# A change to a kernel

A Trainium2 kernel in raw Bass. Each change is traced through the code before it is run; then its result is given, and at the end why.

## The inputs

The reference program's inputs, by name, type and shape:

~~~text
x: float32 [8, 256, 512]
ctx_2048: float32 [8, 256, 512]
L0_xattn_Wq: float32 [512, 512]
L0_xattn_bq: float32 [512]
L0_xattn_Wkv: float32 [512, 1024]
L0_xattn_bkv: float32 [1024]
L0_xattn_Wp: float32 [512, 512]
L0_xattn_bp: float32 [512]
L0_ffn_w_gating: float32 [2, 512, 2048]
L0_ffn_w_linear: float32 [2048, 512]
~~~

## The kernel

This version passes the check below. Parts that the changes do not touch are left out, as marked.

~~~python
import concourse.bass as bass
from concourse import mybir
from contextlib import ExitStack
import math
FP32 = mybir.dt.float32
BF16 = mybir.dt.bfloat16
FP16 = mybir.dt.float16
FP8 = mybir.dt.float8e4
U8 = mybir.dt.uint8
U16 = mybir.dt.uint16
I8 = mybir.dt.int8
ALU = mybir.AluOpType
ACT = mybir.ActivationFunctionType
AX_X = mybir.AxisListType.X
P = 128
T = 2048
D = 512
H = 16
HD = D // H
NT = T // P
DC = D // P
F = 2048
BANK = 512
PARTS = 3
GROUP = 4
NG = H // GROUP
STAGES = 2
GROUPS_KEPT = 3
PBUF = 4
HB = H // 2
KEYS = T
PAIRED = (0, 1)
ROUND = 12582912.0
PROB_UNIT = float(2 ** 24)
LN255 = math.log(255.0)
SCALE = float(1.0 / math.sqrt(HD))
EPS = 1e-5
E4M3_SHIFT = float(2 ** 20)
E4M3_LEAST = 24576.0
def wait(eng, sem, value):
    if isinstance(value, int) and value <= 0:
        return
    eng.wait_ge(sem, value)
def carry(eng, passed):
    eng.sem_inc(passed, 1)
def projections(nc, x2, xT_d, cT_d, A_Wq, A_bq, A_Wkv, A_bkv, keep):
    k3T, vint, vscale, vout, qint, stats, ident, identb, qrep = keep
    QUAD = 4
    NQ = NT // QUAD
    ctx = ExitStack()
    with ctx:
        sb = lambda name, shape, dt: ctx.enter_context(nc.sbuf_tensor(name, shape, dt))
        pb = lambda name: ctx.enter_context(nc.psum_tensor(name, [P, BANK], FP32))
        sem = lambda name: ctx.enter_context(nc.semaphore(name))
        Wkv = sb("Wkv", [P, DC, 2 * D], FP32)
        Wq = sb("Wq", [P, DC, D], FP32)
        cols = sb("cols", [P, 2, DC, QUAD * P], FP32)
        x_in = sb("x_in", [P, 2, D], FP32)
        bk = sb("bk", [P, D], FP32)
        bv = sb("bv", [P, D], FP32)
        bq = sb("bq", [P, D], FP32)
        kf = sb("kf", [P, 2, H, HD], FP32)
        qf = sb("qf", [P, 2, H, HD], FP32)
        Vf = sb("Vf", [P, NT, D], FP32)
        vmax = sb("vmax", [P, D], FP32)
        vquad = sb("vquad", [P, D], FP32)
        krep = sb("krep", [P, 2, H, P // HD, HD], BF16)
        bn = sb("bn", [P, 2, 6], FP32)
        mv = sb("mv", [P, NT, 2], FP32)
        std = sb("std", [P, NT], FP32)
        rstd = sb("rstd", [P, NT], FP32)
        kmax = sb("kmax", [P, H], FP32)
        kscale = sb("kscale", [P, H], FP32)
# ... lines 74 to 78 left out
        vdiag = kf[:, 0, :, :].rearrange("p h d -> p (h d)").rearrange("p (c t) -> p c t", c=DC)
        wmean = qf[:, 0, :, :].rearrange("p h d -> p (h d)")
        row = bk
        ps_k = [pb(f"ps_k{i}") for i in range(2)]
# ... lines 83 to 92 left out
        s_bn, s_mv, s_var, s_std, s_rstd = (sem("bn_done"), sem("mean_var"), sem("variance_eps"), sem("std_done"),
                                            sem("rstd_done"))
        s_kf, s_kmax, s_kscale, s_krecip = sem("k_biased"), sem("k_max"), sem("k_scale"), sem("k_recip")
        s_kdiv, s_kround, s_kval = sem("k_divided"), sem("k_rounded"), sem("k_value")
        s_khi, s_krest, s_kmid, s_klo = sem("k_hi"), sem("k_rest"), sem("k_mid"), sem("k_lo")
        s_k3T = [sem(f"k_transposed{i}") for i in range(2)]
        s_kpad = sem("k_padding")
        s_vf, s_vmax, s_vquad = sem("v_biased"), sem("v_max"), sem("v_quad_max")
        s_qf, s_qmax, s_qscale, s_qrecip = sem("q_biased"), sem("q_max"), sem("q_scale"), sem("q_recip")
        s_qdiv, s_qint = sem("q_divided"), sem("q_rounded")
        s_ident0, s_ident, s_ones, s_bq = sem("ident_zero"), sem("ident_ready"), sem("ones_ready"), sem("bq_scaled")
        s_identb = sem("ident_bf16")
        s_wm_ps, s_wm, s_wc = sem("wq_mean_in_psum"), sem("wq_mean"), sem("wq_centred")
        s_vmT, s_vm4, s_vs, s_vr, s_vdiag, s_vrow, s_row = (sem("vmaxT_in_psum"), sem("vmax_channel"), sem("v_scale"),
                                                            sem("v_recip"), sem("v_diag"), sem("v_recip_row"),
                                                            sem("v_recip_row_kept"))
        s_vdiv, s_vint, s_vsum = sem("v_divided"), sem("v_rounded"), sem("v_out_scale")
        s_stat, s_qrep0 = sem("q_stats"), sem("first_q_repeated")
        columns = (cT_d.rearrange("(c p) t -> p c t", p=P), xT_d.rearrange("(c p) t -> p c t", p=P))
        def load_weights(eng, c, half, s):
            eng.dma_start(Wkv[:, c, half * D:(half + 1) * D], A_Wkv[c * P:(c + 1) * P, half * D:(half + 1) * D]).then_inc(s, 16)
        with nc.Block() as block:
            @block.sync
            def _(sp):
                def load_columns(G):
                    g = G % NQ
                    if 2 <= G <= NQ + 1:
                        sp.wait_ge(s_v_ps, QUAD * (G - 1))
                    if G > NQ + 1:
                        sp.wait_ge(s_q_ps, QUAD * (G - 1 - NQ))
                    sp.dma_start(cols[:, G % 2, :, :], columns[G // NQ][:, :, g * QUAD * P:(g + 1) * QUAD * P]).then_inc(s_cols[G % 2], 16)
                def load_rows(n):
                    wait(sp, s_bn, n - 1)
                    sp.dma_start(x_in[:, n % 2, :], x2[n * P:(n + 1) * P, :]).then_inc(s_x[n % 2], 16)
                def k_transposes(n):
                    p = n % 2
                    sp.wait_ge(s_kpad, 1)
                    sp.wait_ge(s_klo, n + 1)
                    sp.dma_start_transpose(k3T[:, :, n * P:(n + 1) * P], krep[:, p, :, :, :].rearrange("t h a d -> t (h a d)")).then_inc(s_k3T[p], 16)
                sp.dma_start(cols[:, 0, :, 0:P], columns[0][:, :, 0:P]).then_inc(s_first, 16)
                for c in (1, 3):
                    load_weights(sp, c, 0, s_wk[c])
                for c in (1, 3):
                    load_weights(sp, c, 1, s_wv[c])
                sp.dma_start(cols[:, 0, :, P:QUAD * P], columns[0][:, :, P:QUAD * P]).then_inc(s_cols[0], 16)
                load_rows(0)
                load_rows(1)
                load_columns(1)
                sp.dma_start(Wq[:, :, :], A_Wq.rearrange("(c p) n -> p c n", p=P)).then_inc(s_wq, 16)
                for n in range(NT):
                    if n % QUAD == 0 and n > 0:
                        load_columns(n // QUAD + 1)
                    if n + 2 < NT:
                        load_rows(n + 2)
                    if n > 0:
                        k_transposes(n - 1)
                load_columns(NQ + 1)
                k_transposes(NT - 1)
                for G in range(NQ + 2, 2 * NQ):
                    load_columns(G)
                for p in range(2):
                    sp.wait_ge(s_k3T[p], 16 * (NT // 2))
            @block.gpsimd
            def _(pool):
                nc.gpsimd.memset(ident[:, :], 0.0).then_inc(s_ident0, 1)
                nc.gpsimd.memset(krep[:, :, :, PARTS, :], 0.0).then_inc(s_kpad, 1)
                pool.wait_ge(s_ident0, 1)
                nc.gpsimd.affine_select(out=ident[:, :], in_=ident[:, :], compare_op=ALU.not_equal, fill=1.0,
                                        base=0, pattern=[[-1, P]], channel_multiplier=1).then_inc(s_ident, 1)
                pool.wait_ge(s_ident, 1)
                nc.gpsimd.tensor_copy(identb[:, :], ident[:, :]).then_inc(s_identb, 1)
                nc.gpsimd.memset(ones[:, :], 1.0).then_inc(s_ones, 1)
                for n in range(NT):
                    p = n % 2
                    pool.wait_ge(s_khi, n + 1)
                    nc.gpsimd.tensor_tensor(kf[:, p, :, :], kf[:, p, :, :], krep[:, p, :, 0, :], ALU.subtract).then_inc(s_krest, 1)
                    if QUAD <= n < QUAD + DC:
                        c = n - QUAD
                        pool.wait_ge(s_wm, 1)
                        nc.gpsimd.tensor_tensor(Wq[:, c, :], Wq[:, c, :], wmean, ALU.subtract).then_inc(s_wc, 1)
                pool.wait_ge(s_qint, 1)
                nc.gpsimd.tensor_copy(qrep[:, :, :, :], qint[:, 0:D].rearrange("p (h d) -> p h d", h=H).unsqueeze(2).broadcast_to(
                    [P, H, PARTS, HD])).then_inc(s_qrep0, 1)
                pool.wait_ge(s_row, 1)
                for n in range(NT):
                    nc.gpsimd.tensor_tensor(Vf[:, n, :], Vf[:, n, :], row[:, :], ALU.mult).then_inc(s_vdiv, 1)
                pool.wait_ge(s_qrep0, 1)
            @block.scalar
            def _(act):
                for c in (0, 2):
                    load_weights(act, c, 0, s_wk[c])
                act.dma_start(bk[:, :], A_bkv[0:D].partition_broadcast(P)).then_inc(s_bk, 16)
                for c in (0, 2):
                    load_weights(act, c, 1, s_wv[c])
                act.dma_start(bv[:, :], A_bkv[D:2 * D].partition_broadcast(P)).then_inc(s_bv, 16)
                act.dma_start(bq[:, :], A_bq.partition_broadcast(P)).then_inc(s_bqin, 16)
                for n in range(NT):
                    p = n % 2
                    act.wait_ge(s_kval, n + 1)
                    wait(act, s_k3T[p], 16 * (n // 2))
                    nc.scalar.copy(krep[:, p, :, 0, :], kf[:, p, :, :]).then_inc(s_khi, 1)
                    act.wait_ge(s_krest, n + 1)
                    nc.scalar.copy(krep[:, p, :, 1, :], kf[:, p, :, :]).then_inc(s_kmid, 1)
                    if n == QUAD - 1:
                        act.wait_ge(s_wm_ps, 1)
                        nc.scalar.activation(wmean, ps_m[:, :], ACT.Copy, scale=1.0 / D).then_inc(s_wm, 1)
                act.wait_ge(s_var, 1)
                nc.scalar.activation(std[:, :], mv[:, :, 1], ACT.Sqrt).then_inc(s_std, 1)
                act.wait_ge(s_vrow, 1)
                act.wait_ge(s_kf, NT)
                nc.scalar.copy(row[:, :], ps_r[:, :]).then_inc(s_row, 1)
            @block.tensor
            def _(pe):
                def token_columns(G, n):
                    if G == 0 and n == 0:
                        pe.wait_ge(s_first, 16)
                    elif G == 0 and n == 1:
                        pe.wait_ge(s_cols[0], 16)
                    elif n % QUAD == 0:
                        pe.wait_ge(s_cols[G % 2], 16 * (G // 2 + 1))
                def product(out, G, n, weights, start, done, first=None):
                    for c in range(DC):
                        if n == 0 and first is not None:
                            pe.wait_ge(first[c], 16)
                        last = nc.tensor.matmul(out[:, :], cols[:, G % 2, c, (n % QUAD) * P:(n % QUAD + 1) * P],
                                                weights[:, c, start:start + D], start=(c == 0), stop=(c == DC - 1))
                    last.then_inc(done, 1)
                for n in range(NT):
                    p = n % 2
                    token_columns(n // QUAD, n)
                    wait(pe, s_kf, n - 1)
                    product(ps_k[p], n // QUAD, n, Wkv, 0, s_k_ps, s_wk)
                    wait(pe, s_vf, n - 1)
                    product(ps_v[p], n // QUAD, n, Wkv, D, s_v_ps, s_wv)
                    if n == 2:
                        pe.wait_ge(s_wq, 16)
                        pe.wait_ge(s_ones, 1)
                        for c in range(DC):
                            last = nc.tensor.matmul(ps_m[:, :], ones[:, :], Wq[:, c, :], start=(c == 0), stop=(c == DC - 1))
                        last.then_inc(s_wm_ps, 1)
                pe.wait_ge(s_wc, DC)
                for n in range(NT):
                    if n == 3:
                        pe.wait_ge(s_vmax, NQ + 1)
                        pe.wait_ge(s_wm, 1)
                        pe.wait_ge(s_ident, 1)
                        for c in range(DC):
                            last = nc.tensor.transpose(ps_m[:, c * P:(c + 1) * P], vmax[:, c * P:(c + 1) * P], ident[:, :])
                        last.then_inc(s_vmT, 1)
                    if n == 5:
                        pe.wait_ge(s_vdiag, DC)
                        for c in range(DC):
                            last = nc.tensor.matmul(ps_r[:, c * P:(c + 1) * P], ones[:, :], vdiag[:, c, :], start=True, stop=True)
                        last.then_inc(s_vrow, 1)
                    G = NQ + n // QUAD
                    token_columns(G, n)
                    wait(pe, s_qf, n - 1)
                    product(ps_q[n % 2], G, n, Wq, 0, s_q_ps)
            @block.vector
            def _(dve):
# ... lines 253 to 258 left out
                def v_largest(g):
                    dve.wait_ge(s_vf, QUAD * (g + 1))
                    wait(dve, s_vmax, g + 1)
                    nc.vector.tensor_reduce(vquad[:, :], Vf[:, QUAD * g:QUAD * (g + 1), :].rearrange("p n d -> p d n"), axis=AX_X,
                                            op=ALU.max, apply_absolute_value=True).then_inc(s_vquad, 1)
                    dve.wait_ge(s_vquad, g + 1)
                    nc.vector.tensor_tensor(vmax[:, :], vmax[:, :], vquad[:, :], ALU.max).then_inc(s_vmax, 1)
# ... lines 266 to 269 left out
                def keys(n):
# ... lines 271 to 275 left out
                    wait(dve, s_klo, n - 1)
                    nc.vector.tensor_tensor(flat(kf, p), ps_k[p][:, :], bk[:, :], ALU.add).then_inc(s_kf, 1)
                    if n > 0:
                        v_biased(n - 1)
                    dve.wait_ge(s_kf, n + 1)
                    nc.vector.tensor_reduce(kmax[:, :], k, axis=AX_X, op=ALU.max,
                                            apply_absolute_value=True).then_inc(s_kmax, 1)
                    dve.wait_ge(s_x[p], 16 * (n // 2 + 1))
                    nc.vector.bn_stats(bn[:, p, :], x_in[:, p, :]).then_inc(s_bn, 1)
# ... lines 285 to 292 left out
                    dve.wait_ge(s_krecip, n + 1)
                    nc.vector.tensor_tensor(k, k, krecip[:, :].unsqueeze(2).broadcast_to([P, H, HD]), ALU.mult).then_inc(s_kdiv, 1)
                    if n % QUAD == 0 and n > 0:
                        v_largest(n // QUAD - 1)
                    dve.wait_ge(s_kdiv, n + 1)
                    nc.vector.tensor_scalar(flat(kf, p), flat(kf, p), ROUND, -ROUND, ALU.add, ALU.add).then_inc(s_kround, 1)
                    dve.wait_ge(s_kround, n + 1)
                    nc.vector.tensor_tensor(k, k, kscale[:, :].unsqueeze(2).broadcast_to([P, H, HD]), ALU.mult).then_inc(s_kval, 1)
                def q_scaled(n):
                    p = n % 2
                    dve.wait_ge(s_q_ps, n + 1)
                    wait(dve, s_qint, n - 1)
                    if n == 0:
                        dve.wait_ge(s_wc, DC)
                    nc.vector.scalar_tensor_tensor(out=flat(qf, p), in0=ps_q[p][:, :], scalar=rstd[:, n:n + 1], in1=bq[:, :],
                                                   op0=ALU.mult, op1=ALU.add).then_inc(s_qf, 1)
                    dve.wait_ge(s_qf, n + 1)
                    nc.vector.tensor_reduce(qmax[:, p, :], qf[:, p, :, :], axis=AX_X, op=ALU.max,
                                            apply_absolute_value=True).then_inc(s_qmax, 1)
                def q_divided(n):
                    p = n % 2
                    dve.wait_ge(s_qrecip, n + 1)
                    nc.vector.tensor_tensor(qf[:, p, :, :], qf[:, p, :, :], stats[:, n, 1, :].unsqueeze(2).broadcast_to([P, H, HD]),
                                            ALU.mult).then_inc(s_qdiv, 1)
                def q_scale(n):
                    dve.wait_ge(s_qmax, n + 1)
                    nc.vector.tensor_scalar(stats[:, n, 0, :], qmax[:, n % 2, :], 1.0 / 127.0, 1e-8, ALU.mult,
                                            ALU.max).then_inc(s_qscale, 1)
                def q_recip(n):
                    dve.wait_ge(s_qscale, n + 1)
                    nc.vector.reciprocal(stats[:, n, 1, :], stats[:, n, 0, :]).then_inc(s_qrecip, 1)
                def q_rounded(n):
                    dve.wait_ge(s_qdiv, n + 1)
                    nc.vector.tensor_scalar(qint[:, n * D:(n + 1) * D], flat(qf, n % 2), ROUND, -ROUND,
                                            ALU.add, ALU.add).then_inc(s_qint, 1)
                def v_scales():
                    dve.wait_ge(s_vmT, 1)
                    nc.vector.tensor_reduce(vm4[:, :], ps_m[:, :].rearrange("p (c t) -> p c t", c=DC),
                                            axis=AX_X, op=ALU.max).then_inc(s_vm4, 1)
                    dve.wait_ge(s_vm4, 1)
                    nc.vector.tensor_scalar(vscale[:, :], vm4[:, :], 1.0 / 127.0, 1e-8, ALU.mult, ALU.max).then_inc(s_vs, 1)
                    dve.wait_ge(s_vs, 1)
                    nc.vector.reciprocal(vr4[:, :], vscale[:, :]).then_inc(s_vr, 1)
                    nc.vector.tensor_scalar(vout[:, :], vscale[:, :], PROB_UNIT, None, ALU.mult).then_inc(s_vsum, 1)
                    dve.wait_ge(s_vr, 1)
                    dve.wait_ge(s_klo, NT)
                    for c in range(DC):
                        nc.vector.tensor_scalar(vdiag[:, c, :], ident[:, :], vr4[:, c:c + 1], None, ALU.mult).then_inc(s_vdiag, 1)
                def v_rounded(g):
                    dve.wait_ge(s_vdiv, QUAD * (g + 1))
                    nc.vector.tensor_scalar(vint[:, QUAD * g:QUAD * (g + 1), :], Vf[:, QUAD * g:QUAD * (g + 1), :], ROUND, -ROUND,
                                            ALU.add, ALU.add).then_inc(s_vint, 1)
                nc.vector.memset(vmax[:, :], 0.0).then_inc(s_vmax, 1)
# ... lines 346 to 361 left out
                for n in range(NT):
                    q_scaled(n)
                    if n > 0:
                        q_divided(n - 1)
                    q_scale(n)
                    if n > 0:
                        q_rounded(n - 1)
                    q_recip(n)
                    if n == 3:
                        v_scales()
                    if n in (9, 11, 13, 14):
                        v_rounded((9, 11, 13, 14).index(n))
                q_divided(NT - 1)
                q_rounded(NT - 1)
                dve.wait_ge(s_qdiv, NT)
                nc.vector.tensor_scalar(stats[:, :, 1, :], stats[:, :, 0, :], -1.0, None, ALU.mult).then_inc(s_stat, 1)
                dve.wait_ge(s_stat, 1)
                dve.wait_ge(s_qint, NT)
                dve.wait_ge(s_vint, NQ)
                dve.wait_ge(s_vsum, 1)
def attention(nc, x2, A_Wp, A_bp, A_wg, A_wl, x1_d, wg_d, wl_d, keep, x1_mv):
    k3T, vint, vscale, vout, qint, stats, ident, identb, qrep = keep
    WN = 2 * NT
    WG = 2 * D * F // P // WN
    WL = F * D // P // WN
    WC = WG + WL
    wg_flat = A_wg.rearrange("a (b r) f -> (a b) (r f)", b=P // 2).rearrange("p (n c) -> n p c", c=WG)
    wgd_flat = wg_d.rearrange("a (b r) f -> (a b) (r f)", b=P // 2).rearrange("p (n c) -> n p c", c=WG)
    wl_flat = A_wl.rearrange("(p r) f -> p (r f)", p=P).rearrange("p (n c) -> n p c", c=WL)
    wld_flat = wl_d.rearrange("(p r) f -> p (r f)", p=P).rearrange("p (n c) -> n p c", c=WL)
    TILES = NT * H
    ctx = ExitStack()
    with ctx:
        sb = lambda name, shape, dt: ctx.enter_context(nc.sbuf_tensor(name, shape, dt))
        sem = lambda name: ctx.enter_context(nc.semaphore(name))
# ... lines 397 to 400 left out
        Wp = sb("Wp", [P, DC, D], FP32)
        bp = sb("bp", [P, D], FP32)
        xres = sb("xres", [P, D], FP32)
        x1 = sb("x1", [P, D], FP32)
        attn = sb("attn", [P, DC, P], FP32)
        attnT = sb("attnT", [P, DC, P], FP32)
        least = sb("least", [P, 2], FP32)
        staged = sb("staged_scores", [P, STAGES, KEYS], FP32)
        floor = sb("floor", [P, 2], FP32)
        zero = sb("zero", [P, 1], FP32)
        log255 = sb("log255", [P, 1], FP32)
        bias = sb("bias", [P, 2], FP32)
        sums = sb("sums", [P, 2, H], FP32)
        rtotal = sb("rtotal", [P, H], FP32)
        bn = sb("bn2", [P, 6], FP32)
        w_out = sb("w_out", [P, WC], BF16)
        w_in = sb("w_in", [P, WC], FP32)
        w_sig = sb("w_sig", [P, WC], FP32)
        ps_most = [ctx.enter_context(nc.psum_tensor(f"scores_most{i}", [P, 3, BANK], FP32)) for i in range(2)]
        ps_last = ctx.enter_context(nc.psum_tensor("scores_last", [P, BANK], FP32))
        pm = ctx.enter_context(nc.psum_tensor("misc", [P, BANK], FP32))
        pq = pm[:, :].bitcast(BF16).rearrange("p (h t) -> p h t", h=HB)
        s_scores = sem("scores_ready")
        s_least, s_floor, s_bias, s_const = sem("row_least"), sem("row_floor"), sem("bias_ready"), sem("constants")
        s_exp = sem("exp_written")
        s_probT = [sem(f"prob_transposed{i}") for i in range(PBUF)]
        s_split = sem("pairs_split")
        halves_out = probT[:, :, :, :, :].rearrange("p g j k q -> p (g j k q)").bitcast(U16).rearrange(
            "p (g j c e q) -> p g j c e q", g=GROUPS_KEPT, j=GROUP, e=2, q=P)
        word_bytes = wordsT[:, :, :, :].rearrange("p b c q -> p (b c q)").bitcast(U8).rearrange(
            "p (b c q e) -> p b c e q", b=2, q=P, e=2)
        s_qrep, s_qT, s_q3T = sem("q_repeated"), sem("q_transposed_in_psum"), sem("q_transposed")
        s_pv, s_attn = sem("pv_in_psum"), sem("attn_copied")
        s_rtotal = sem("softmax_recips")
        s_R, s_attnT = sem("recip_rows_in_psum"), sem("attn_normalised")
        s_proj, s_x1 = sem("projection_in_psum"), sem("x1_ready")
        s_xres, s_xb, s_x1out = sem("x_in_again"), sem("x_biased"), sem("x1_stored")
        s_bn, s_kept = sem("bn2_done"), sem("moments_kept")
        s_wabs = sem("w_abs")
        s_win, s_wsig, s_wsum, s_wr, s_wout = (sem("w_loaded"), sem("w_sigma"), sem("w_summed"),
                                               sem("w_rounded"), sem("w_stored"))
        s_Wp, s_bp = sem("Wp_in"), sem("bp_in")
        def prob_at(j, n):
            lo = j * KEYS - sum(i < j for i in PAIRED) * KEYS // 2
            return prob[:, lo:lo + n]
        def scored(T, u):
            return 4 * T + u + 1
        def paired(T):
            return T % GROUP in PAIRED
        def pair_number(T):
            return T // GROUP * len(PAIRED) + T % GROUP
        with nc.Block() as block:
            @block.sync
            def _(sp):
                def residual_in(t):
                    sp.wait_ge(s_x1, t)
                    sp.dma_start(xres[:, :], x2[t * P:(t + 1) * P, :]).then_inc(s_xres, 16)
                sp.dma_start(Wp[:, :, :], A_Wp.rearrange("(c p) n -> p c n", p=P)).then_inc(s_Wp, 16)
                sp.dma_start(bp[:, :], A_bp.partition_broadcast(P)).then_inc(s_bp, 16)
                sp.dma_start(xres[:, :], x2[0:P, :]).then_inc(s_xres, 16)
                for T in range(TILES):
                    t, h = T // H, T % H
                    G, j = T // GROUP, T % GROUP
                    sp.wait_ge(s_exp, T + 1)
                    if paired(T):
                        i = pair_number(T)
                        wait(sp, s_split, i - 1)
                        sp.dma_start_transpose(wordsT[:, i % 2, :, :], prob_at(j, KEYS // 2)).then_inc(s_probT[j], 16)
                    else:
                        wait(sp, s_pv, G - GROUPS_KEPT + 1)
                        sp.dma_start_transpose(probT[:, G % GROUPS_KEPT, j, :, :], prob_at(j, KEYS).bitcast(FP16)).then_inc(s_probT[j], 16)
                    if h == 2 and t > 1:
                        residual_in(t - 1)
                residual_in(NT - 1)
            @block.gpsimd
            def _(pool):
                def q_repeat(t):
                    src = qint[:, t * D:(t + 1) * D].rearrange("p (h d) -> p h d", h=H)
                    nc.gpsimd.tensor_copy(qrep[:, :, :, :], src.unsqueeze(2).broadcast_to([P, H, PARTS, HD])).then_inc(s_qrep, 1)
                def biased_residual(t):
                    wait(pool, s_x1out, 16 * t)
                    pool.wait_ge(s_xres, 16 * (t + 1))
                    nc.gpsimd.tensor_tensor(xres[:, :], xres[:, :], bp[:, :], ALU.add).then_inc(s_xb, 1)
                def store(t):
                    pool.wait_ge(s_x1, t + 1)
                    pool.dma_start(x1_d[t * P:(t + 1) * P, :], x1[:, :]).then_inc(s_x1out, 16)
                def load_weights(n):
                    wait(pool, s_wr, n)
                    pool.dma_start(w_in[:, 0:WG], wg_flat[n, :, :]).then_inc(s_win, 16)
                    pool.dma_start(w_in[:, WG:WC], wl_flat[n, :, :]).then_inc(s_win, 16)
                def round_weights(n):
                    pool.wait_ge(s_wabs, n + 1)
                    nc.gpsimd.tensor_scalar(w_sig[:, :], w_sig[:, :], E4M3_LEAST, None, ALU.max).then_inc(s_wsig, 1)
                    pool.wait_ge(s_wsig, n + 1)
                    nc.gpsimd.tensor_tensor(w_in[:, :], w_in[:, :], w_sig[:, :], ALU.add).then_inc(s_wsum, 1)
                    pool.wait_ge(s_wsum, n + 1)
                    wait(pool, s_wout, n * 32)
                    nc.gpsimd.tensor_tensor(w_out[:, :], w_in[:, :], w_sig[:, :], ALU.subtract).then_inc(s_wr, 1)
                    pool.wait_ge(s_wr, n + 1)
                    pool.dma_start(wgd_flat[n, :, :], w_out[:, 0:WG]).then_inc(s_wout, 16)
                    pool.dma_start(wld_flat[n, :, :], w_out[:, WG:WC]).then_inc(s_wout, 16)
                    if n + 1 < WN:
                        load_weights(n + 1)
                def split(G):
                    for j in PAIRED:
                        i = pair_number(GROUP * G + j)
                        pool.wait_ge(s_probT[j], 16 * (G + 1))
                        if j == 0:
                            wait(pool, s_pv, G - GROUPS_KEPT + 1)
                        nc.gpsimd.tensor_copy(halves_out[:, G % GROUPS_KEPT, j, :, :, :], word_bytes[:, i % 2, :, :, :]).then_inc(s_split, 1)
                nc.gpsimd.memset(zero[:, :], 0.0).then_inc(s_const, 1)
                nc.gpsimd.memset(log255[:, :], LN255).then_inc(s_const, 1)
                pool.wait_ge(s_bp, 16)
                load_weights(0)
                for t in range(NT):
                    split(NG * t)
                    if t + 1 < NT:
                        pool.wait_ge(s_qT, 2 * t + 2)
                        q_repeat(t + 1)
                    if t > 1:
                        store(t - 2)
                    round_weights(2 * t)
                    split(NG * t + 1)
                    if t > 0:
                        biased_residual(t - 1)
                    split(NG * t + 2)
                    round_weights(2 * t + 1)
                    split(NG * t + 3)
                store(NT - 2)
                biased_residual(NT - 1)
                store(NT - 1)
                pool.wait_ge(s_x1out, 16 * NT)
                pool.wait_ge(s_wout, 32 * WN)
            @block.tensor
            def _(pe):
                def pv(G, c):
# ... lines 537 to 543 left out
                    for kb in range(c * NT // 2, (c + 1) * NT // 2):
                        for j in range(GROUP):
                            last = nc.tensor.matmul(pm[j * HD:(j + 1) * HD, 0:P],
                                                    vint[:, kb, g * P + j * HD:g * P + (j + 1) * HD],
                                                    probT[:, G % GROUPS_KEPT, j, kb, :], start=(kb == 0),
                                                    stop=(kb == NT - 1), skip_group_check=True)
                    if c == 1:
                        last.then_inc(s_pv, 1)
                def recip_rows(t):
                    pe.wait_ge(s_rtotal, t + 1)
                    for h in range(H):
                        g, j = h // GROUP, h % GROUP
                        last = nc.tensor.matmul(pm[j * HD:(j + 1) * HD, g * P:(g + 1) * P],
                                                rtotal[:, h:h + 1].broadcast_to([P, HD]), ident[:, :],
                                                start=True, stop=True, skip_group_check=True)
                    last.then_inc(s_R, 1)
                def project(t, c):
                    if c == 0:
                        pe.wait_ge(s_attnT, t + 1)
                        pe.wait_ge(s_Wp, 16)
                    last = nc.tensor.matmul(pm[:, :], attnT[:, c, :], Wp[:, c, :], start=(c == 0), stop=(c == DC - 1),
                                            skip_group_check=True)
                    if c == DC - 1:
                        last.then_inc(s_proj, 1)
                def q_transposes(t, b):
                    wait(pe, s_qrep, t)
                    for h in range(HB):
                        last = nc.tensor.transpose(pq[0:PARTS * HD, h, :],
                                                   qrep[:, b * HB + h, :, :].rearrange("t a d -> t (a d)"), identb[:, :])
                    last.then_inc(s_qT, 1)
                def scores(T, u):
                    t, h = T // H, T % H
                    if u == 0 and h % HB == 0:
                        pe.wait_ge(s_q3T, 2 * t + 1 + h // HB)
                    if u == 0:
                        wait(pe, s_least, T - 1)
                    if u == 3:
                        wait(pe, s_floor, T)
                    out = ps_last[:, :] if u == 3 else ps_most[T % 2][:, u, :]
                    nc.tensor.matmul(out, q3T[0:PARTS * HD, h, :],
                                     k3T[0:PARTS * HD, h, u * BANK:(u + 1) * BANK],
                                     start=True, stop=True).then_inc(s_scores, 1)
                def jobs(t, h):
                    if t > 0 and h in (1, 2):
                        if h == 1 and t > 1:
                            pe.wait_ge(s_x1, t - 1)
                        if h == 1 and t == 1:
                            pe.wait_ge(s_attn, 2)
                        pv(NG * t - 2, h - 1)
                    if t < NT and h == 3:
                        if t > 0:
                            pe.wait_ge(s_attn, NG * t - 1)
                        else:
                            pe.wait_ge(s_q3T, 1)
                        q_transposes(t, 1)
                    if t > 0 and h in (4, 5):
                        if h == 4 and t < NT:
                            pe.wait_ge(s_q3T, 2 * t + 2)
                        if h == 4 and t == NT:
                            pe.wait_ge(s_attn, NG * t - 1)
                        pv(NG * t - 1, h - 4)
                    if t > 0 and h == 6:
                        pe.wait_ge(s_attn, NG * t)
                        recip_rows(t - 1)
                    if t < NT and h in (8, 9):
                        if h == 8 and t > 0:
                            pe.wait_ge(s_attnT, t)
                        if h == 8 and t == 0:
                            pe.wait_ge(s_q3T, 2)
                        pv(NG * t, h - 8)
                    if t + 1 < NT and h == 10:
                        pe.wait_ge(s_attn, NG * t + 1)
                        q_transposes(t + 1, 0)
                    if t < NT and h in (12, 13):
                        if h == 12 and t + 1 < NT:
                            pe.wait_ge(s_q3T, 2 * t + 3)
                        if h == 12 and t + 1 == NT:
                            pe.wait_ge(s_attn, NG * t + 1)
                        pv(NG * t + 1, h - 12)
                    if t > 0 and h in (14, 15):
                        if h == 14 and t < NT:
                            pe.wait_ge(s_attn, NG * t + 2)
                        project(t - 1, 2 * h - 28)
                        project(t - 1, 2 * h - 27)
                q_transposes(0, 0)
                for u in range(3):
                    scores(0, u)
                for T in range(TILES):
                    scores(T, 3)
                    if T + 1 < TILES:
                        for u in range(3):
                            scores(T + 1, u)
                    jobs(T // H, T % H)
                for h in range(H):
                    jobs(NT, h)
            @block.vector
            def _(dve):
                def totals(t):
                    dve.wait_ge(s_exp, H * (t + 1))
                    wait(dve, s_R, t)
                    nc.vector.reciprocal(rtotal[:, :], sums[:, t % 2, :]).then_inc(s_rtotal, 1)
# ... lines 645 to 657 left out
                def moments(t):
                    dve.wait_ge(s_bn, t + 1)
                    nc.vector.bn_aggr(x1_mv[:, t, :], bn[:, :]).then_inc(s_kept, 1)
                def lower(T, u, n, scores, start, out):
                    t, h = T // H, T % H
                    return nc.vector.tensor_tensor_reduce(staged[:, T % STAGES, u * BANK:(u + n) * BANK], scores,
                                                          zero[:, :].broadcast_to([P, n * BANK]), stats[:, t, 1, h:h + 1], start,
                                                          ALU.add, ALU.min, out)
                def most(T):
                    dve.wait_ge(s_scores, scored(T, 2))
                    wait(dve, s_exp, T - STAGES + 1)
                    wait(dve, s_floor, T - 1)
                    lower(T, 0, 3, ps_most[T % 2][:, :, :].rearrange("p b k -> p (b k)"), 3.0e38,
                          least[:, T % 2:T % 2 + 1]).then_inc(s_least, 1)
                def last(T):
                    dve.wait_ge(s_scores, scored(T, 3))
                    dve.wait_ge(s_least, T + 1)
                    wait(dve, s_bias, T - 1)
                    lower(T, 3, 1, ps_last[:, :], least[:, T % 2:T % 2 + 1],
                          floor[:, T % 2:T % 2 + 1]).then_inc(s_floor, 1)
                def jobs(t, h):
                    if 0 < t <= NT:
                        if h == 1:
                            totals(t - 1)
                        if h == 7:
                            normalise(t - 1)
                    if t > 1:
                        if h == 0:
                            residual(t - 2)
                        if h == 3:
                            row_stats(t - 2)
                        if h == 4:
                            moments(t - 2)
                dve.wait_ge(s_const, 2)
                for T in range(TILES):
                    most(T)
                    last(T)
                    jobs(T // H, T % H)
                for slot in range(NT * H, NT * H + H + 5):
                    jobs(slot // H, slot % H)
                dve.wait_ge(s_kept, NT)
            @block.scalar
            def _(act):
                def q_columns(t, b):
                    act.wait_ge(s_qT, t * 2 + b + 1)
                    nc.scalar.copy(q3T[0:PARTS * HD, b * HB:(b + 1) * HB, :], pq[0:PARTS * HD, :, :]).then_inc(s_q3T, 1)
                def weight_magnitudes(n):
                    act.wait_ge(s_win, n * 32 + 32)
                    wait(act, s_wr, n)
                    nc.scalar.activation(w_sig[:, :], w_in[:, :], ACT.Abs, scale=E4M3_SHIFT).then_inc(s_wabs, 1)
                def scaled(t, g):
                    act.wait_ge(s_pv, t * NG + g + 1)
                    if g == 0:
                        wait(act, s_attnT, t)
                    nc.scalar.activation(attn[:, g, :], pm[:, 0:P], ACT.Copy, scale=vout[:, g:g + 1]).then_inc(s_attn, 1)
                def biased(T):
                    act.wait_ge(s_floor, T + 1)
# ... lines 715 to 717 left out
                def exps(T):
# ... lines 719 to 724 left out
                    if paired(T):
                        out = prob_at(j, KEYS // 2).bitcast(U8).rearrange("p (c r e) -> p c e r", r=P, e=2)
                        src = staged[:, T % STAGES, :].rearrange("p (c e r) -> p c e r", e=2, r=P)
                    else:
                        out, src = prob_at(j, KEYS), staged[:, T % STAGES, :]
                    nc.scalar.activation(out, src, ACT.Exp, bias=bias[:, T % 2:T % 2 + 1], scale=-1.0,
                                         accum_out=sums[:, t % 2, h:h + 1]).then_inc(s_exp, 1)
                def jobs(t, h):
                    if t > 0 and h == 2:
                        scaled(t - 1, 2)
                    if t < NT and h == 3:
                        q_columns(t, 1)
                    if t > 0 and h == 5:
                        scaled(t - 1, 3)
                    if t < NT and h == 7:
                        weight_magnitudes(2 * t)
                    if t < NT and h == 9:
                        scaled(t, 0)
                    if h == 10 and t + 1 < NT:
                        q_columns(t + 1, 0)
                    if t < NT and h == 13:
                        scaled(t, 1)
                    if t < NT and h == 15:
                        weight_magnitudes(2 * t + 1)
# ... lines 749 to 756 left out
def ffn(nc, x1_d, wg_d, wl_d, out2, x1_mv, identb):
    TC = BANK
    NC = T // TC
    TT = TC // P
    HT = F // P
    PIECES = HT // 4
    LAG = 4
    HID_BUFFERS = 6
    def linear_at(h):
        return {LAG: (), LAG + 1: (0, 1)}.get(h, (h - LAG,))
    ctx = ExitStack()
    with ctx:
        sb = lambda name, shape, dt: ctx.enter_context(nc.sbuf_tensor(name, shape, dt))
        pb = lambda name: ctx.enter_context(nc.psum_tensor(name, [P, BANK], FP32))
        sem = lambda name: ctx.enter_context(nc.semaphore(name))
# ... lines 772 to 811 left out
            def store(sp, c):
                sp.wait_ge(s_of, TT * (c + 1))
                sp.dma_start(out2[c * TC:(c + 1) * TC, :].rearrange("(a p) d -> p a d", p=P), of[:, :, :]).then_inc(s_store, 16)
            @block.sync
            def _(sp):
                for c in range(NC):
                    sp.dma_start(x1[:, c * TT:(c + 1) * TT, :],
                                 x1_d[c * TC:(c + 1) * TC, :].rearrange("(a p) d -> p a d", p=P)).then_inc(s_x1[c], 16)
                    if c == 0:
                        weights(sp, 0)
                for i in range(1, PIECES):
                    weights(sp, i)
                for c in range(NC):
                    store(sp, c)
                sp.wait_ge(s_store, 16 * NC)
            @block.scalar
            def _(act):
                act.wait_ge(s_var, 1)
                nc.scalar.activation(std[:, :], x1_mv[:, :, 1], ACT.Sqrt).then_inc(s_std, 1)
                def y_columns(c):
                    for t in range(c * TT, (c + 1) * TT):
                        act.wait_ge(s_yT_ps, t + 1)
                        nc.scalar.copy(yT[:, :, t * P:(t + 1) * P], y_ps[t % 4]).then_inc(s_yT, 1)
                y_columns(0)
                def outputs(c):
                    for a in range(TT):
                        act.wait_ge(s_o, c * TT + a + 1)
                        wait(act, s_of, (c - 1) * TT + a + 1)
                        nc.scalar.copy(ob[:, a, :], ps_o[a][:, :]).then_inc(s_ob, 1)
                def magnitude(n, b):
                    act.wait_ge(s_prod, n + 1)
                    wait(act, s_hid, n - 1)
                    nc.scalar.activation(shifted[:, b, :], act_b[:, b, :], ACT.Abs, scale=E4M3_SHIFT).then_inc(s_abs, 1)
                def body(c, first):
                    for h in range(HT):
                        n = c * HT + h
                        b = h % 2
                        act.wait_ge(s_g, n + 1)
                        wait(act, s_gelu, n - 1)
                        nc.scalar.copy(gate[:, b, :], ps_g[b][:, :]).then_inc(s_gate, 1)
                        act.wait_ge(s_u, n + 1)
                        wait(act, s_prod, n - 1)
                        nc.scalar.copy(up[:, b, :], ps_u[b][:, :]).then_inc(s_up, 1)
                        if not (first and h == 0):
                            magnitude(n - 1, 1 - b)
                        act.wait_ge(s_gate, n + 1)
                        nc.scalar.activation(gelu[:, b, :], gate[:, b, :], ACT.Gelu_apprx_tanh).then_inc(s_gelu, 1)
                        if first and h < NC - 1:
                            y_columns(h + 1)
                        if h == LAG - 1 and not first:
                            outputs(c - 1)
                body(0, True)
                body(1, False)
                with act.Fori(2, NC) as c:
                    body(c, False)
                magnitude(NC * HT - 1, (HT - 1) % 2)
                outputs(NC - 1)
# ... lines 869 to 972 left out
def build(nc, A_x, A_xT, A_cT, A_Wq, A_bq, A_Wkv, A_bkv, A_Wp, A_bp, A_wg, A_wl, out):
    x2 = A_x.rearrange("b s d -> (b s) d")
    out2 = out.rearrange("b s d -> (b s) d")
    x1_d = nc.dram_tensor("x1_scratch", (T, D), FP32, kind="Internal").ap()
    wg_d = nc.dram_tensor("wg_scratch", (2, D, F), BF16, kind="Internal").ap()
    wl_d = nc.dram_tensor("wl_scratch", (F, D), BF16, kind="Internal").ap()
    with nc.sbuf_tensor("x1_mv", [P, NT, 2], FP32) as x1_mv, nc.sbuf_tensor("identb", [P, P], BF16) as identb:
      ctx = ExitStack()
      with ctx:
        sb = lambda name, shape, dt: ctx.enter_context(nc.sbuf_tensor(name, shape, dt))
        keep = (
            sb("k3T", [P, H, T], BF16),
            sb("vint", [P, NT, D], FP16),
            sb("vscale", [P, DC], FP32),
            sb("vout", [P, DC], FP32),
            sb("qint", [P, NT * D], I8),
            sb("stats", [P, NT, 2, H], FP32),
            sb("ident", [P, P], FP32),
            identb,
            sb("qrep", [P, H, PARTS, HD], BF16),
        )
        projections(nc, x2, A_xT, A_cT, A_Wq, A_bq, A_Wkv, A_bkv, keep)
        attention(nc, x2, A_Wp, A_bp, A_wg, A_wl, x1_d, wg_d, wl_d, keep, x1_mv)
      ffn(nc, x1_d, wg_d, wl_d, out2, x1_mv, identb)
_INS = ['x', 'x_columns', 'ctx_2048_columns', 'L0_xattn_Wq', 'L0_xattn_bq', 'L0_xattn_Wkv', 'L0_xattn_bkv', 'L0_xattn_Wp', 'L0_xattn_bp',
        'L0_ffn_w_gating', 'L0_ffn_w_linear']
def kernel(**inputs):
# ... lines 1000 to 1008 left out
    for name in _INS:
        a = _np.ascontiguousarray(laid[name])
        arrays[f"in_{name}_dram"] = a
        args.append(nc.dram_tensor(f"in_{name}_dram", a.shape, _mybir.dt.from_np(a.dtype), kind="ExternalInput").ap())
    args.append(nc.dram_tensor("out_0_dram", (8, 256, 512), _mybir.dt.float32, kind="ExternalOutput").ap())
    build(nc, *args)
    r = _run(nc, [arrays], core_ids=[0])
    return r.results[0]["out_0_dram"]
~~~

## The check

Each version is built for the chip and then run in the instruction-level simulator with its race detector on. The run must end, and the outputs must be finite and agree with the reference within bounds. A version can fail by a data race, a semaphore race, a deadlock, NaN or inf, wrong values, a read of memory that it has not written, or a refusal by the build. The simulator fills memory that was never written with NaN and refuses most reads of bytes that still belong to an earlier tile.

## Change 1, to the kernel above

~~~diff
--- before.py
+++ after.py
@@ -24,7 +24,7 @@
 PARTS = 3
 GROUP = 4
 NG = H // GROUP
-STAGES = 2
+STAGES = 3
 GROUPS_KEPT = 3
 PBUF = 4
 HB = H // 2
@@ -44,7 +44,7 @@
 def carry(eng, passed):
     eng.sem_inc(passed, 1)
 def projections(nc, x2, xT_d, cT_d, A_Wq, A_bq, A_Wkv, A_bkv, keep):
-    k3T, vint, vscale, vout, qint, stats, ident, identb, qrep = keep
+    k3T, vint, vscale, vout, q_d, qlast, stats, ident, identb, qrep = keep
     QUAD = 4
     NQ = NT // QUAD
     ctx = ExitStack()
@@ -61,6 +61,7 @@
         bq = sb("bq", [P, D], FP32)
         kf = sb("kf", [P, 2, H, HD], FP32)
         qf = sb("qf", [P, 2, H, HD], FP32)
+        qint = sb("qint", [P, NT - 1, D], I8)
         Vf = sb("Vf", [P, NT, D], FP32)
         vmax = sb("vmax", [P, D], FP32)
         vquad = sb("vquad", [P, D], FP32)
@@ -99,7 +100,7 @@
         s_kpad = sem("k_padding")
         s_vf, s_vmax, s_vquad = sem("v_biased"), sem("v_max"), sem("v_quad_max")
         s_qf, s_qmax, s_qscale, s_qrecip = sem("q_biased"), sem("q_max"), sem("q_scale"), sem("q_recip")
-        s_qdiv, s_qint = sem("q_divided"), sem("q_rounded")
+        s_qdiv, s_qint, s_qout = sem("q_divided"), sem("q_rounded"), sem("q_stored")
         s_ident0, s_ident, s_ones, s_bq = sem("ident_zero"), sem("ident_ready"), sem("ones_ready"), sem("bq_scaled")
         s_identb = sem("ident_bf16")
         s_wm_ps, s_wm, s_wc = sem("wq_mean_in_psum"), sem("wq_mean"), sem("wq_centred")
@@ -152,6 +153,10 @@
                     load_columns(G)
                 for p in range(2):
                     sp.wait_ge(s_k3T[p], 16 * (NT // 2))
+                for n in range(1, NT - 1):
+                    sp.wait_ge(s_qint, n + 1)
+                    sp.dma_start(q_d[n * P:(n + 1) * P, :], qint[:, n, :]).then_inc(s_qout, 16)
+                sp.wait_ge(s_qout, 16 * (NT - 2))
             @block.gpsimd
             def _(pool):
                 nc.gpsimd.memset(ident[:, :], 0.0).then_inc(s_ident0, 1)
@@ -171,7 +176,7 @@
                         pool.wait_ge(s_wm, 1)
                         nc.gpsimd.tensor_tensor(Wq[:, c, :], Wq[:, c, :], wmean, ALU.subtract).then_inc(s_wc, 1)
                 pool.wait_ge(s_qint, 1)
-                nc.gpsimd.tensor_copy(qrep[:, :, :, :], qint[:, 0:D].rearrange("p (h d) -> p h d", h=H).unsqueeze(2).broadcast_to(
+                nc.gpsimd.tensor_copy(qrep[:, :, :, :], qint[:, 0, :].rearrange("p (h d) -> p h d", h=H).unsqueeze(2).broadcast_to(
                     [P, H, PARTS, HD])).then_inc(s_qrep0, 1)
                 pool.wait_ge(s_row, 1)
                 for n in range(NT):
@@ -323,7 +328,7 @@
                     nc.vector.reciprocal(stats[:, n, 1, :], stats[:, n, 0, :]).then_inc(s_qrecip, 1)
                 def q_rounded(n):
                     dve.wait_ge(s_qdiv, n + 1)
-                    nc.vector.tensor_scalar(qint[:, n * D:(n + 1) * D], flat(qf, n % 2), ROUND, -ROUND,
+                    nc.vector.tensor_scalar(qint[:, n, :] if n + 1 < NT else qlast[:, :], flat(qf, n % 2), ROUND, -ROUND,
                                             ALU.add, ALU.add).then_inc(s_qint, 1)
                 def v_scales():
                     dve.wait_ge(s_vmT, 1)
@@ -380,7 +385,7 @@
                 dve.wait_ge(s_vint, NQ)
                 dve.wait_ge(s_vsum, 1)
 def attention(nc, x2, A_Wp, A_bp, A_wg, A_wl, x1_d, wg_d, wl_d, keep, x1_mv):
-    k3T, vint, vscale, vout, qint, stats, ident, identb, qrep = keep
+    k3T, vint, vscale, vout, q_d, qlast, stats, ident, identb, qrep = keep
     WN = 2 * NT
     WG = 2 * D * F // P // WN
     WL = F * D // P // WN
@@ -407,6 +412,7 @@
         least = sb("least", [P, 2], FP32)
         staged = sb("staged_scores", [P, STAGES, KEYS], FP32)
         floor = sb("floor", [P, 2], FP32)
+        qrow = sb("qrow", [P, 2, D], I8)
         zero = sb("zero", [P, 1], FP32)
         log255 = sb("log255", [P, 1], FP32)
         bias = sb("bias", [P, 2], FP32)
@@ -420,7 +426,7 @@
         ps_last = ctx.enter_context(nc.psum_tensor("scores_last", [P, BANK], FP32))
         pm = ctx.enter_context(nc.psum_tensor("misc", [P, BANK], FP32))
         pq = pm[:, :].bitcast(BF16).rearrange("p (h t) -> p h t", h=HB)
-        s_scores = sem("scores_ready")
+        s_most, s_last = sem("most_scores_ready"), sem("last_scores_ready")
         s_least, s_floor, s_bias, s_const = sem("row_least"), sem("row_floor"), sem("bias_ready"), sem("constants")
         s_exp = sem("exp_written")
         s_probT = [sem(f"prob_transposed{i}") for i in range(PBUF)]
@@ -429,7 +435,7 @@
             "p (g j c e q) -> p g j c e q", g=GROUPS_KEPT, j=GROUP, e=2, q=P)
         word_bytes = wordsT[:, :, :, :].rearrange("p b c q -> p (b c q)").bitcast(U8).rearrange(
             "p (b c q e) -> p b c e q", b=2, q=P, e=2)
-        s_qrep, s_qT, s_q3T = sem("q_repeated"), sem("q_transposed_in_psum"), sem("q_transposed")
+        s_qin, s_qrep, s_qT, s_q3T = sem("q_row_in"), sem("q_repeated"), sem("q_transposed_in_psum"), sem("q_transposed")
         s_pv, s_attn = sem("pv_in_psum"), sem("attn_copied")
         s_rtotal = sem("softmax_recips")
         s_R, s_attnT = sem("recip_rows_in_psum"), sem("attn_normalised")
@@ -443,8 +449,6 @@
         def prob_at(j, n):
             lo = j * KEYS - sum(i < j for i in PAIRED) * KEYS // 2
             return prob[:, lo:lo + n]
-        def scored(T, u):
-            return 4 * T + u + 1
         def paired(T):
             return T % GROUP in PAIRED
         def pair_number(T):
@@ -452,12 +456,16 @@
         with nc.Block() as block:
             @block.sync
             def _(sp):
+                def q_row_in(t):
+                    wait(sp, s_qrep, t - 2)
+                    sp.dma_start(qrow[:, t % 2, :], q_d[t * P:(t + 1) * P, :]).then_inc(s_qin, 16)
                 def residual_in(t):
                     sp.wait_ge(s_x1, t)
                     sp.dma_start(xres[:, :], x2[t * P:(t + 1) * P, :]).then_inc(s_xres, 16)
                 sp.dma_start(Wp[:, :, :], A_Wp.rearrange("(c p) n -> p c n", p=P)).then_inc(s_Wp, 16)
                 sp.dma_start(bp[:, :], A_bp.partition_broadcast(P)).then_inc(s_bp, 16)
                 sp.dma_start(xres[:, :], x2[0:P, :]).then_inc(s_xres, 16)
+                q_row_in(1)
                 for T in range(TILES):
                     t, h = T // H, T % H
                     G, j = T // GROUP, T % GROUP
@@ -471,11 +479,15 @@
                         sp.dma_start_transpose(probT[:, G % GROUPS_KEPT, j, :, :], prob_at(j, KEYS).bitcast(FP16)).then_inc(s_probT[j], 16)
                     if h == 2 and t > 1:
                         residual_in(t - 1)
+                    if h == 10 and t + 2 < NT - 1:
+                        q_row_in(t + 2)
                 residual_in(NT - 1)
             @block.gpsimd
             def _(pool):
                 def q_repeat(t):
-                    src = qint[:, t * D:(t + 1) * D].rearrange("p (h d) -> p h d", h=H)
+                    if t + 1 < NT:
+                        pool.wait_ge(s_qin, 16 * t)
+                    src = (qrow[:, t % 2, :] if t + 1 < NT else qlast[:, :]).rearrange("p (h d) -> p h d", h=H)
                     nc.gpsimd.tensor_copy(qrep[:, :, :, :], src.unsqueeze(2).broadcast_to([P, H, PARTS, HD])).then_inc(s_qrep, 1)
                 def biased_residual(t):
                     wait(pool, s_x1out, 16 * t)
@@ -582,7 +594,7 @@
                     out = ps_last[:, :] if u == 3 else ps_most[T % 2][:, u, :]
                     nc.tensor.matmul(out, q3T[0:PARTS * HD, h, :],
                                      k3T[0:PARTS * HD, h, u * BANK:(u + 1) * BANK],
-                                     start=True, stop=True).then_inc(s_scores, 1)
+                                     start=True, stop=True).then_inc(s_last if u == 3 else s_most, 1)
                 def jobs(t, h):
                     if t > 0 and h in (1, 2):
                         if h == 1 and t > 1:
@@ -626,13 +638,14 @@
                         project(t - 1, 2 * h - 28)
                         project(t - 1, 2 * h - 27)
                 q_transposes(0, 0)
-                for u in range(3):
-                    scores(0, u)
+                for T in range(2):
+                    for u in range(3):
+                        scores(T, u)
                 for T in range(TILES):
                     scores(T, 3)
-                    if T + 1 < TILES:
+                    if T + 2 < TILES:
                         for u in range(3):
-                            scores(T + 1, u)
+                            scores(T + 2, u)
                     jobs(T // H, T % H)
                 for h in range(H):
                     jobs(NT, h)
@@ -664,13 +677,13 @@
                                                           zero[:, :].broadcast_to([P, n * BANK]), stats[:, t, 1, h:h + 1], start,
                                                           ALU.add, ALU.min, out)
                 def most(T):
-                    dve.wait_ge(s_scores, scored(T, 2))
+                    dve.wait_ge(s_most, 3 * T + 3)
                     wait(dve, s_exp, T - STAGES + 1)
                     wait(dve, s_floor, T - 1)
                     lower(T, 0, 3, ps_most[T % 2][:, :, :].rearrange("p b k -> p (b k)"), 3.0e38,
                           least[:, T % 2:T % 2 + 1]).then_inc(s_least, 1)
                 def last(T):
-                    dve.wait_ge(s_scores, scored(T, 3))
+                    dve.wait_ge(s_last, T + 1)
                     dve.wait_ge(s_least, T + 1)
                     wait(dve, s_bias, T - 1)
                     lower(T, 3, 1, ps_last[:, :], least[:, T % 2:T % 2 + 1],
@@ -689,8 +702,10 @@
                         if h == 4:
                             moments(t - 2)
                 dve.wait_ge(s_const, 2)
+                most(0)
                 for T in range(TILES):
-                    most(T)
+                    if T + 1 < TILES:
+                        most(T + 1)
                     last(T)
                     jobs(T // H, T % H)
                 for slot in range(NT * H, NT * H + H + 5):
@@ -985,7 +1000,8 @@
             sb("vint", [P, NT, D], FP16),
             sb("vscale", [P, DC], FP32),
             sb("vout", [P, DC], FP32),
-            sb("qint", [P, NT * D], I8),
+            nc.dram_tensor("q_scratch", (T, D), I8, kind="Internal").ap(),
+            sb("qlast", [P, D], I8),
             sb("stats", [P, NT, 2, H], FP32),
             sb("ident", [P, P], FP32),
             identb,
~~~

### Trace

1. The diff, hunk by hunk.
   - `STAGES` 2 to 3: `staged` gets three slots of 2048 FP32.
   - The `keep` tuple carries `q_d` and `qlast` instead of `qint`. `qint` becomes a local `[P, 15, 512]` I8 tensor of `projections`.
   - New `s_qout`. Sync stores rows 1..14 of `qint` to `q_d` and waits.
   - The Pool copy reads `qint[:, 0, :]`. `q_rounded` writes `qint[:, n, :]`, or `qlast` for n=15.
   - `attention`: new `qrow` `[P, 2, D]` I8, `s_qin`, `q_row_in`. `q_repeat` reads `qrow` or `qlast`.
   - `s_scores` splits into `s_most` and `s_last`; `scored` goes.
   - PE issues the three "most" products two tiles ahead, and DVE runs `most(T + 1)` before `last(T)`.
   - `build`: DRAM `q_scratch`, SBUF `qlast`.

2. Who writes the query rows? DVE `q_rounded(n)` fills slots 0..14 for n=0..14 and `qlast` for n=15, each incrementing `s_qint`. Pool reads slot 0 after `s_qint` 1. Sync's loop `range(1, NT - 1)` gives n=1..14: row 1 waits for 2, row 14 for 15. `load_columns(7)` is already issued before this loop, so the queries can advance while sync waits. Every stored slot is written before its DMA.

3. Can `s_qout` be met by a mixture of increments? Fourteen DMAs may be in flight on it. The only wait is `16 * (NT - 2)` = 224 = 14*16, the full sum, so it is met only when all have landed. The Trainium skill, "DMA: Bandwidth & Descriptors", says that only the full increment means the data has landed; 224 is that. Both the DRAM rows and the freed `qint` bytes are therefore settled before sync leaves the first block.

4. Reads of `q_d`. `q_row_in(1)` is issued first; later calls come at h=10 with `t + 2 < 15`, giving rows 2..14. Those are exactly the stored rows. `q_repeat(t)` takes `qrow` for t=1..14 and `qlast` for t=15; row 0 was put in `qrep` by the first phase. No row is missing.

5. `s_qin` is one semaphore for two slots. Can row 2's increments help meet Pool's wait of 16 for row 1? Row 2 is issued after sync's T=10 step. Before it, at T=9 (G=2, j=1), `i` = 5 and `wait(sp, s_split, i - 1)` needs 4. `split(0)` gives 2 and `split(1)` gives the third and fourth. On Pool, `split(1)` follows `q_repeat(1)`, whose `pool.wait_ge(s_qin, 16)` has then been passed. So row 1 has landed before row 2 is issued.
   Middle trip, t=7: row 9 is issued after T=121, where i = 30*2+1 = 61 and the wait is 60. `split(29)` ends at 60 and follows `q_repeat(8)`, which waited for 128. Last, t=12: row 14 is issued after T=201, i=101, wait 100; `split(49)` ends at 100 and follows `q_repeat(13)`. Only one load is ever outstanding against a wait.

6. Overwriting `qrow`. Row 3 goes to slot 1, which `q_repeat(1)` read; its wait is `s_qrep` 1. Row 14 goes to slot 0, read by `q_repeat(12)`; its wait is 12. `q_repeat(1)` makes the count 1, so the numbers match. Rows 1 and 2 are first uses. The wait is already satisfied when step 5's split wait passes, so it cannot stall sync. Row t+1 is issued at T = 16(t-1)+10, and Pool wants it after `split(4t)`: no circular need there.

7. PSUM slots of the scores. `ps_most` has 6 banks, `ps_last` and `misc` one each: 8 in all. PE's start is most(0), most(1), (0,3), then most(2) into slot 0 behind `wait(pe, s_least, T - 1)` = 1, which is `most(0)` done. At T=100, most(102) waits for 101, the completion of DVE `most(100)`. At T=253, most(255) waits for 254. `ps_last` for T waits `s_floor` T, so `last(T-1)` has read it. PE's write and DVE's concurrent read are always in different banks.

8. Counts. PE increments `s_most` three times per tile in tile order; DVE waits `3 * T + 3`: 3, 6, and 768 for T=255. `s_last` waits T+1. Each has a single incrementing engine, and PE matmuls complete in order according to the Trainium skill, "TensorE: Matmul & The Clock Gate". Both waits name the right product.

9. DVE slots. `most(T+1)` writes `least[(T+1)%2]` before `last(T)` reads `least[T%2]`: different columns. Its earlier reader `last(T-1)` is covered by `wait(dve, s_floor, T - 1)`, which for T+1 is T. `last(T)` waits `s_least` T+1. `floor[T%2]` keeps its `s_bias` T-1 wait. For `staged`, `most(T)` waits `s_exp` T-2, hence exps(T-3) has finished with slot T%3; `most(3)` waits 1. `last(T)` writes the same slot after that. Scalar's `biased` waits `s_floor` T+1, which includes both parts. The remainder of `biased` and `exps` is left out, and the diff does not alter it.

10. Does the earlier issue reach `q3T` too soon? Scores for h=8 are issued at loop h=6, after `q_transposes(t, 1)` at h=3; scores for the next h=0 at loop h=14, after h=10. The `s_q3T` waits 2t+2 and 2(t+1)+1 still precede the reads. The opposite hazard: a `q_columns` overwrite follows `s_qT`, whose transposes come after all older scores of that half on PE. At T=22, for example, PE wants `s_q3T` 4, supplied by Scalar's h=3 job of t=1. Nothing that supplies it needs a later PE instruction.

11. Deadlock over the two-tile lead. PE's jobs at T now need `most(T)`, whose `s_exp` need is T-2. Before, they needed `most(T-1)` with two stages, also T-2. DVE's jobs at T now need `most(T+1)`, with `s_exp` T-1, the same figure as the old `most(T)`. `most(T+1)` needs products issued at PE loop T-1, while `last(T)` already needs PE loop T. So `s_rtotal`, `s_R`, `s_attnT` and `s_proj` gain no later supplier. Loops 254 and 255 issue no most products; `most(255)` runs in DVE's trip 254. Also, no implicit order is lost for `rtotal`, `attnT` or `sums`: DVE job positions still follow `last(T)`.

12. Space in `attention`. Kept: 65536 + 16384 + 32 + 512 + 2048 + 512 + 3072 + 128 + 256 = 88480. Printed locals: Wp 8192, five of 2048 = 10240, staged 24576, qrow 1024, w_out 1536, w_in and w_sig 6144, small ones 248: 51960. The declarations left out can be sized from their views: q3T 4096, prob 6144 two-byte elements = 12288, probT 49152, wordsT 4096, in all 69632. The total is 210072 against about 208 KiB, leaving about 2,800 bytes. Nine small tensors rounded to 32 bytes cost under 300. It fits, though the left-out sizes are derived. In `projections` 7680 + 512 = 8192, the old `qint` size.

13. Operands. The I8 outputs of `tensor_scalar` are 2-D like `flat(qf, ...)`. Pool reads I8 from SBUF as before. The DMAs carry I8 to I8, so there is no cast on the hardware queue. `scored` and `s_scores` have no printed use remaining.

14. Weighing. No step led to a fault. The riskiest new access is the `qrow` load sharing `s_qin`, closed by `wait(sp, s_split, i - 1)` at h=9; next comes the space margin of about 2,800 bytes. The forecast is that the version passes.

Verdict before the run: it passes the check (chance of passing: 90 in 100).

### Result

The version passed the check. It also gave the right result on a Trainium2 chip.

## Why change 1 passed

A near version failed with a semaphore race:

~~~text
SemaphoreRace: SP (I-1278) waits for semaphore $100 q_stored >= 16, which can be met by SP (I-153) (incremented it to 16) and also by SP (I-181) (incremented it to 240): on hardware the wait may pass after either.
~~~

From that version to this one (the hunks that bear on the fault; 9 others are left out):

~~~diff
--- before.py
+++ after.py
@@ -154,7 +154,8 @@
                 for p in range(2):
                     sp.wait_ge(s_k3T[p], 16 * (NT // 2))
-                for n in range(1, NT):
+                for n in range(1, NT - 1):
                     sp.wait_ge(s_qint, n + 1)
-                    sp.dma_start(q_d[n * P:(n + 1) * P, :], qint[:, n * D:(n + 1) * D]).then_inc(s_qout, 16)
+                    sp.dma_start(q_d[n * P:(n + 1) * P, :], qint[:, n, :]).then_inc(s_qout, 16)
+                sp.wait_ge(s_qout, 16 * (NT - 2))
             @block.gpsimd
             def _(pool):
@@ -457,5 +458,4 @@
             def _(sp):
                 def q_row_in(t):
-                    sp.wait_ge(s_qout, 16 * t)
                     wait(sp, s_qrep, t - 2)
                     sp.dma_start(qrow[:, t % 2, :], q_d[t * P:(t + 1) * P, :]).then_inc(s_qin, 16)
~~~

The easiest place to break is `s_qout`. Sync issues fourteen stores, n = 1..14, with no landing wait between them, all incrementing that one semaphore. Only the total is then unambiguous: `sp.wait_ge(s_qout, 16 * (NT - 2))` asks for 224 = 14 × 16. All rows have therefore landed in `q_d` before the same engine issues `q_row_in(1)`.

The near version carried the semaphore into `attention`. It issued fifteen stores, total 240, and waited there with `sp.wait_ge(s_qout, 16 * t)`. For t = 1 that is 16, and the message says it can be met by I-153, which made it 16, and by I-181, which made it 240. These are likely the first and last of the fifteen stores, since 240 = 15 × 16. Row 1 could be read before it had landed.

The rule comes from the message and from the Trainium skill, "DMA: Bandwidth & Descriptors": when DMAs in flight share a semaphore, a partial count does not say which has landed.

`s_qin` also serves many loads but stays sound. `wait(sp, s_split, i - 1)` at h = 9 holds each h = 10 load back until Pool has passed its wait for the previous row.

The trace in hindsight. The forecast was right. Step 3 decided it: it asked about mixed increments on `s_qout` and closed on 224 = 14 × 16, the place where the near version failed. Step 5 closed the like question for `s_qin`; its values 4, 60 and 100 recount correctly. Step 12 is false in a detail, "Nine small tensors rounded to 32 bytes": eight printed tensors are under 32 bytes (`least`, `floor`, `zero`, `log255`, `bias`, `bn`, `vscale`, `vout`), costing 168 bytes if rounded. Its 210072 recounts. Step 12 also derived left-out sizes from views, and step 9 left parts of `biased` and `exps` unseen; the pass settles both doubts for the build and the simulator, and the chip run gave the right result.

To carry over. When a change issues several DMAs on one semaphore without waiting in between, check that every wait asks for the sum of all increments issued so far. Otherwise find the line that orders each increment the wait does not count after the wait, or after the increments that it counts.
